# A change to a kernel

A Trainium2 kernel in raw Bass. Each change is traced through the code before it is run; then its result is given, and at the end why.

## The inputs

From the reference program:

~~~python
kernel_name = 'mk_adj_resnorm_d4_adj_r2_ae16e1'
~~~

The reference program's inputs, by name, type and shape:

~~~text
x: float32 [16, 512, 128]
adj: float32 [512, 512]
L0_gnn_alpha_train: float32 [512]
L0_gnn_w: float32 [128, 128]
L0_gnn_d: float32 [128]
L0_gnn_fc_in_w: float32 [128, 128]
L0_gnn_fc_in_b: float32 [128]
L1_gnn_W1: float32 [256, 128]
L1_gnn_b1: float32 [256]
L1_gnn_g1: float32 [256]
L1_gnn_be1: float32 [256]
L1_gnn_W2: float32 [128, 256]
L1_gnn_b2: float32 [128]
L1_gnn_g2: float32 [128]
L1_gnn_be2: float32 [128]
L2_gnn_W: float32 [128, 384]
L3_gnn_W: float32 [128, 128]
L3_gnn_a: float32 [256, 1]
~~~

## The kernel

This version passes the check below. Parts that the changes do not touch are left out, as marked.

~~~python
from contextlib import ExitStack
from math import factorial
import concourse.bass as bass
from concourse import mybir
F32 = mybir.dt.float32
F32R = mybir.dt.float32r
BF16 = mybir.dt.bfloat16
ALU = mybir.AluOpType
ACT = mybir.ActivationFunctionType
AX = mybir.AxisListType
P = 128
B, N, D = 16, 512, 128
NT = N // P
STEPS = 8
DT = 1.0 / STEPS
BABY = 3
H, HD = 4, D // 4
CH = 256 // P
EPS = 1e-5
MASKED = -1.0e30
CREDIT = 2
def after(b, per, k=None):
# ... lines 23 to 33 left out
def setup_constants(nc, ctx, m, ins, bank):
    def sb(name, shape, dt=F32):
        return ctx.enter_context(nc.sbuf_tensor(name, shape, dt))
    m.X = sb("X", [P, B, NT, D])
    m.ident = sb("ident", [P, P])
    m.identb = sb("identb", [P, P], BF16)
    m.neg_half = sb("neg_half", [P, 16])
    m.mask_ij = sb("mask_ij", [P, NT, N], BF16)
    m.mask_ji = sb("mask_ji", [P, NT, N], BF16)
    m.ah_at = nc.sbuf_base
    m.AhT = [sb("AhT_hi", [P, NT, N], F32R), sb("AhT_lo", [P, NT, N], F32R)]
# ... lines 45 to 61 left out
class Norm:
    def __init__(self, nc, ctx, m, name):
        self.m = m
        self.stats = [ctx.enter_context(nc.sbuf_tensor(f"{name}_stats{k}", [P, 4, 6], F32)) for k in range(2)]
        self.aggr = [ctx.enter_context(nc.sbuf_tensor(f"{name}_aggr{k}", [P, 4, 2], F32)) for k in range(2)]
        self.rstd = [ctx.enter_context(nc.sbuf_tensor(f"{name}_rstd{k}", [P, 4], F32)) for k in range(2)]
# ... lines 68 to 70 left out
        self.s_stats, self.s_aggr, self.s_eps, self.s_rstd, self.s_x = (
            ctx.enter_context(nc.semaphore(f"{name}_{x}")) for x in ("stats", "aggr", "eps", "rstd", "x"))
# ... lines 73 to 89 left out
    def root(self, pool, i, parity):
        rstd = self.rstd[parity]
        pool.wait_ge(self.s_aggr, i * 4 + 4)
        pool.wait_ge(self.s_x, (i - 1) * 4)
        hold(pool, self.gate)
        pool.tensor_scalar(rstd[:], self.aggr[parity][:, :, 1], EPS, 1.0, ALU.add, ALU.mult).then_inc(self.s_eps, 1)
        pool.wait_ge(self.s_eps, i + 1)
        pool.tensor_tensor(rstd[:], rstd[:], self.m.neg_half[:, 0:4], ALU.pow).then_inc(self.s_rstd, 1)
# ... lines 98 to 121 left out
def layer0(nc, m, ins, bank):
    GB = 2
    groups = B // GB
    with ExitStack() as own:
        def sb(name, shape, dt=F32):
            return own.enter_context(nc.sbuf_tensor(name, shape, dt))
        sems = []
        def sem(name):
            sems.append(nc.alloc_semaphore("l0_" + name))
            return sems[-1]
# ... lines 132 to 140 left out
        G = [sb(f"G{k}", [P, BABY, NT, GB * D]) for k in range(2)]
# ... lines 142 to 144 left out
        norm = Norm(nc, own, m, "n0")
        A = sb("A", [P, NT, N])
        L = nc.alloc_sbuf_tensor_at("L", [P, NT, N], F32, offset=z_at)
# ... lines 148 to 157 left out
        RV = in_G("RV", [P, 9, D])
# ... lines 159 to 162 left out
        wT = in_G("wT", [P, D])
        wTs = in_G("wTs", [P, D])
        bB = in_G("bB", [P, P])
        ones = in_G("ones", [P, P])
        dY = in_G("dY", [P, NT, P])
        junk = in_G("junk", [P, N])
        junkA = nc.alloc_sbuf_tensor_at("junkA", [P, N], F32, offset=m.ah_at)
        junkB = nc.alloc_sbuf_tensor_at("junkB", [P, P], F32, offset=m.ah_at + 4 * N)
        d_col = sb("d_col", [P, 1])
# ... lines 172 to 178 left out
        deg = sb("deg", [P, 4, NT])
        dinv = sb("dinv", [P, NT])
        c_c, c_d = col[:, 0, :], col[:, 1, :]
        a_in = [sem(f"a_in{t}") for t in range(NT)]
# ... lines 183 to 189 stand in the diff
        t_LT = sem("t_LT"); c_LT = sem("c_LT"); v_LT = sem("v_LT")
        p_Lh = sem("p_Lh"); p_Ll = sem("p_Ll"); v_Ll = sem("v_Ll")
        t_L2 = sem("t_L2"); c_L2 = sem("c_L2"); v_L2 = sem("v_L2")
        t_L3 = sem("t_L3"); c_L3 = sem("c_L3"); v_L3 = sem("v_L3")
        c_Y1 = sem("c_Y1"); p_dY = sem("p_dY"); t_Yr = sem("t_Yr"); v_Y2 = sem("v_Y2"); v_bias = sem("v_bias")
        v_cs = sem("v_cB_scaled")
        c_rs = sem("c_row_sums"); t_AT = sem("t_AT"); c_AT = sem("c_AT"); v_mji = sem("v_mji"); v_mij = sem("v_mij")
        v_deg = sem("v_deg"); v_dg = sem("v_diag"); p_dinv = sem("p_dinv"); v_As = sem("v_As")
        t_Ah = sem("t_Ah"); c_Ah = sem("c_Ah"); v_Ah = sem("v_Ah")
# ... lines 199 to 211 left out
        psum_y, psum_g, psum_h = bank[0:3], bank[3:5], bank[5:7]
        P_of = [p[:].rearrange("p (g i) d -> p g i d", i=BABY) for p in Pj]
        block = own.enter_context(nc.Block())
        STAGE = dict(h=0, y=0, g=0, z=1, p=1, n=1, a=1, N=2, A=2)
        def order(text):
            items = []
            for word in text.split():
                what, k = (word[:2], int(word[2:])) if word[0] in "#" else (word, sum(w == word for w, _ in items))
                items.append((what, k))
# ... lines 221 to 235 stand in the diff
            return [(RV[:, 0:4], first[0][:, 0:4 * D]), (RV[:, 4:8], first[1][:, 0:4 * D]), (RV[:, 8:9], last)]
        Q_BANKS = powers_bank((bank[3], bank[4]), bank[7][:, 0:D])
        C_BANKS = powers_bank((bank[3], bank[4]), bank[7][:, 0:D])
        LT_BANKS = bank[3:7]
        RV_FIRST = (8, 7, 6, 4, 0)
        RV_SCALES = ((1.0,), (1.0,), (1.0 / 2,), (1.0 / 6, 1.0 / 3), (1.0 / 70, 1.0 / 35, 1.0 / 15, 1.0 / 5))
        @block.sync
        def _(sp):
            for t in range(NT):
                sp.dma_start(A[:, t], ins["adj"][t * P:t * P + P]).then_inc(a_in[t], 16)
            for bb in range(GB):
                sp.dma_start(Xf[bb][:], ins["x"][bb].rearrange("(t p) d -> p t d", p=P)).then_inc(x_st[bb], 16)
            for b in range(0, B, 4):
                sp.dma_start(m.X[:, b:b + 4].rearrange("p b t d -> p (b t) d"),
                             ins["x"][b:b + 4].rearrange("b (t p) d -> p (b t) d", p=P)).then_inc(x_in, 16)
            sp.wait_ge(x_in, 16 * (B // 4))
            with sp.Fori(1, groups) as g:
                for bb in range(GB):
                    b = g * GB + bb
                    sp.wait_ge(x_lo, after(b - 2, 1))
                    hold(sp, gate)
                    sp.wait_ge(y_ps, after(b - 2, BABY, 1))
                    hold(sp, gate)
                    sp.dma_start(Xf[bb][:], batch_of(m.X, b)).then_inc(x_st[bb], 16)
        @block.scalar
        def _(act):
            with nc.allow_non_contiguous_dma(reason="512 words once"):
                act.dma_start(al[:], ins["L0_gnn_alpha_train"].rearrange("(t p) -> p t", p=P)).then_inc(al_in, 16)
            act.dma_start(w_sb[:], ins["L0_gnn_w"]).then_inc(w_in, 16)
            act.dma_start(d_col[:], ins["L0_gnn_d"].rearrange("(p a) -> p a", a=1)).then_inc(d_in, 16)
            act.dma_start(fc[:], ins["L0_gnn_fc_in_w"]).then_inc(fc_in, 16)
            act.dma_start(b_col[:], ins["L0_gnn_fc_in_b"].rearrange("(p a) -> p a", a=1)).then_inc(b_in, 16)
            act.sem_inc(x_hi, CREDIT)
            act.sem_inc(y_hi, CREDIT * BABY)
# ... lines 270 to 275 stand in the diff
            act.wait_ge(t_LT, 1)
            for q in range(NT):
                act.copy(LT[0][:, q], LT_BANKS[q][:]).then_inc(c_LT, 1)
            def high(dst, q, ready, done):
                act.wait_ge(ready, q + 1)
                act.copy(dst[0][:, q], psum_h[q % 2][:]).then_inc(done, 1)
            def step(s, par, alive, nth):
                for what, k in order_of(s, "ACT"):
# ... lines 284 to 316 left out
                    elif what == "#C":
                        for n, (dst, (_, src)) in enumerate(zip((cB[:, 0:4], cB[:, 4:8], cB[:, 8:9]), C_BANKS)):
                            act.wait_ge(t_cB, n + 1)
                            act.activation(flat(dst), src, ACT.Copy, scale=40320.0).then_inc(c_cB, 1)
                    elif what == "#P":
                        act.wait_ge(v_Ph, 1)
                        act.copy(flat(Pj[0][:]), flat(Pf[:])).then_inc(c_Ph, 1)
                    elif what == "#Y":
                        act.wait_ge(v_L, NT)
                        for t in range(NT):
                            act.wait_ge(c_Y1, t)
# ... lines 328 to 344 stand in the diff
            pool.memset(m.ident[:], 0.0).then_inc(pool_c, 1)
            pool.memset(ones[:], 1.0).then_inc(pool_c, 1)
            pool.wait_ge(pool_c, 1)
            pool.affine_select(out=m.ident[:], in_=m.ident[:], compare_op=ALU.not_equal, fill=1.0, base=0,
                               pattern=[[-1, P]], channel_multiplier=1).then_inc(pool_c, 1)
            pool.memset(m.neg_half[:], -0.5).then_inc(pool_c, 1)
            for j in range(9):
                pool.memset(coef[:, j:j + 1], 1.0 / factorial(j)).then_inc(pool_c, 1)
            norm.credit_pool(pool, 2)
# ... lines 354 to 362 left out
            for t in range(2):
                pool.wait_ge(p_Lh, t + 1)
                pool.tensor_tensor(Lr[1][:, t], L[:, t], Lr[0][:, t].bitcast(F32), ALU.subtract).then_inc(p_Ll, 1)
            x_low(1, 1)
            def step(s, par, alive, nth):
                if isinstance(s, int) and s == 0:
                    pool.wait_ge(c_Y1, NT)
                    for t in range(NT):
                        pool.tensor_scalar(dY[:, t], m.ident[:], Y[:, 0, t:t + 1], 1.0, ALU.mult, ALU.mult).then_inc(p_dY, 1)
# ... lines 372 to 384 stand in the diff
            dve.sem_inc(y_lo, CREDIT * BABY)
            dve.sem_inc(g_sb, CREDIT * NT)
            dve.sem_inc(z_lo, CREDIT * 2 * NT)
# ... lines 388 to 393 stand in the diff
            dve.reciprocal(col[:, 4, :], col[:, 3, :]).then_inc(v_col, 1)
            dve.wait_ge(v_col, 2)
            dve.tensor_scalar(c_c, col[:, 4, :], DT / 2, None, ALU.mult).then_inc(v_col, 1)
# ... lines 397 to 403 stand in the diff
                    dve.tensor_scalar(L[:, t], A[:, t], c_c[:, t:t + 1], None, ALU.mult).then_inc(v_Ls, 1)
                if t:
                    s = slice(t * P - P, t * P)
                    dve.wait_ge(v_Ls, t)
                    dve.scalar_tensor_tensor(out=L[:, t - 1, s], in0=m.ident[:], scalar=c_d[:, t - 1:t],
# ... lines 409 to 415 stand in the diff
            c_view = cB[:].rearrange("p (g i) d -> p g i d", i=BABY)
            def step(s, par, alive, nth):
                for what, k in order_of(s, "DVE"):
                    if what in STAGE and not alive[STAGE[what]]:
                        continue
                    if what == "y":
                        bb, i = divmod(k, BABY)
                        dve.wait_ge(y_hi, after(s * GB + bb, BABY, i + 1))
                        dve.tensor_tensor(yT[bb][i][1][:], psum_y[i][:], yT[bb][i][0][:].bitcast(F32),
# ... lines 425 to 448 left out
                    elif what in "nN":
# ... lines 450 to 453 left out
                        norm.aggregate(dve, (b + CREDIT) * 2 + u, u)
                    elif what in "aA":
                        u = "aA".index(what)
                        b = s - STAGE[what]
                        norm.apply(dve, (b + CREDIT) * 2 + u, u, four(u),
# ... lines 459 to 461 left out
                        dve.tensor_tensor(LT[1][:, k], LT_BANKS[k][:], LT[0][:, k].bitcast(F32), ALU.subtract).then_inc(v_LT, 1)
# ... lines 463 to 475 stand in the diff
                            dve.tensor_scalar(RV[:, RV_FIRST[k] + n], bank[7][:, n * D:n * D + D], f, None,
                                              ALU.mult).then_inc(v_R, 1)
                    elif what == "#P" and k < 8:
                        dve.wait_ge(c_Q, 3)
                        dve.wait_ge(v_R, 9)
                        dve.wait_ge(v_P, 7 - k)
                        dve.scalar_tensor_tensor(out=flat(Pf[:, 0:k + 1]), in0=flat(RV[:, 8 - k:9]),
                                                 scalar=DT * factorial(k), in1=flat(Pf[:, 0:k + 1]),
                                                 op0=ALU.mult, op1=ALU.add).then_inc(v_P, 1)
                    elif what == "#P" and k == 8:
# ... lines 486 to 490 left out
                        dve.tensor_tensor(Pf[:, 0], Pf[:, 0], m.ident[:], ALU.add).then_inc(v_Ph, 1)
# ... lines 492 to 498 left out
                    elif what == "#c":
# ... lines 500 to 512 stand in the diff
                        if k == 1:
                            dve.wait_ge(c_cB, 3)
                            dve.wait_ge(pool_c, 13)
                            dve.tensor_tensor(cB[:], cB[:], coef[:].rearrange("p (j a) -> p j a", a=1).broadcast_to([P, 9, D]),
                                              ALU.mult).then_inc(v_cs, 1)
# ... lines 518 to 522 left out
                        for t in range(NT):
                            dve.scalar_tensor_tensor(out=bias[:, t], in0=c_view[:, :, k], scalar=Y[:, k - 1, t:t + 1],
                                                     in1=c_view[:, :, 0] if k == 1 else bias[:, t],
                                                     op0=ALU.mult, op1=ALU.add).then_inc(v_bias, 1)
                        if k == 2:
                            dve.wait_ge(v_bias, 2 * NT)
                    elif what == "#i":
                        dve.tensor_scalar(flat(m.mask_ij[:]), flat(A[:]), 0.0, MASKED, ALU.is_equal, ALU.mult).then_inc(v_mij, 1)
                        for t in range(NT):
                            dve.wait_ge(v_dg, t)
# ... lines 533 to 539 stand in the diff
                        dve.scalar_tensor_tensor(out=deg[:, 2], in0=deg[:, 1], scalar=1.0, in1=deg[:, 3], op0=ALU.add,
                                                 op1=ALU.add).then_inc(v_deg, 1)
                    elif what == "#D":
                        dve.wait_ge(t_AT, NT)
                        dve.wait_ge(v_mij, 1)
                        for t in range(NT):
                            s_ = slice(t * P, t * P + P)
                            dve.tensor_tensor(A[:, t, s_], A[:, t, s_], m.ident[:], ALU.add).then_inc(v_As, 1)
                        dve.wait_ge(v_As, NT)
                        dve.wait_ge(p_dinv, 1)
                        for t in range(NT):
# ... lines 551 to 557 stand in the diff
        @block.tensor
        def _(pe):
# ... lines 560 to 562 left out
            def turn(src, q, out, done):
                for t in range(NT):
                    last = pe.transpose(out[:, t * P:t * P + P], src[:, t, q * P:q * P + P], m.ident[:])
                last.then_inc(done, 1)
# ... lines 567 to 580 left out
            def step(s, par, alive, nth):
                for what, k in order_of(s, "PE"):
                    if what in STAGE and not alive[STAGE[what]]:
                        continue
                    if what == "y":
# ... lines 586 to 588 left out
                        if i == 0:
                            pe.wait_ge(x_st[bb], s * 16 + 16)
                            for t in range(NT):
                                last = pe.transpose(psum_y[0][:, t * P:t * P + P], Xf[bb][:, t], m.ident[:])
                        else:
# ... lines 594 to 599 stand in the diff
                                    pe.wait_ge(v_LT, q + 1)
                                last = three_pass(pe, psum_y[i][:], [h[:, q] for h in Xr[bb]], [h[:, q] for h in mat],
# ... lines 602 to 615 left out
                    elif what == "p":
                        t = k % NT
                        if k == 0 and isinstance(s, int) and s == 1:
# ... lines 619 to 621 left out
                        for q in range(NT):
                            last = three_pass(pe, psum_h[k % 2][:, 0:GB * D], [h[:, q, t * P:t * P + P] for h in L3T],
# ... lines 624 to 630 stand in the diff
                        pe.wait_ge(v_R, 9 - n)
                        pe.matmul(bank[7][:, 0:(8 - n) * D], RV[:, n], flat(RV[:, n:8]), start=True, stop=True).then_inc(t_R, 1)
                    elif what == "#Q":
                        pe.wait_ge(v_R, 9)
                        pe.wait_ge(fc_in, 16)
                        for n, (rv, out) in enumerate(Q_BANKS):
# ... lines 637 to 649 left out
                    elif what == "#c":
                        pe.wait_ge(v_L2, NT)
                        if k >= 2:
# ... lines 653 to 674 stand in the diff
def split(dve, high, low, src, s_high, n_high, s_low):
    dve.tensor_copy(high, src).then_inc(s_high, 1)
# ... lines 677 to 682 stand in the diff
        def sb(name, shape, dt=F32):
            return own.enter_context(nc.sbuf_tensor(name, shape, dt))
# ... lines 685 to 696 left out
def layer1_first(nc, m, ins, bank, W1T, W2T, par1, par2, Hb, st1):
    with ExitStack() as own:
        def sb(name, shape, dt=F32):
            return own.enter_context(nc.sbuf_tensor(name, shape, dt))
        def sem(name):
            return own.enter_context(nc.semaphore(name))
# ... lines 703 to 707 left out
        w_in = sem("w_in"); par_in = sem("par_in")
        w_ps = sem("w_in_psum"); w_sb = sem("w_out"); w_hi = sem("w_high"); w_lo = sem("w_low")
# ... lines 710 to 715 stand in the diff
            sp.dma_start(w1[:], ins["L1_gnn_W1"].rearrange("(c p) d -> p c d", p=P)).then_inc(w_in, 16)
            sp.dma_start(flat(w2[:]), ins["L1_gnn_W2"]).then_inc(w_in, 16)
            with nc.allow_non_contiguous_dma(reason="a few hundred words once"):
                for k, n in enumerate(("b1", "g1", "be1")):
# ... lines 720 to 727 stand in the diff
                act.sem_inc(s, CREDIT)
            act.sem_inc(h_sb, CREDIT * CH)
            def step(s, par, alive, nth):
                if alive[0]:
                    act.wait_ge(a_ps, after(s - 2, 1))
                    act.copy(flat(Xr[par][0][:]), batch_flat(m.X, s)).then_inc(x_hi, 1)
                if alive[1]:
                    b = s - 1
                    act.wait_ge(a_ps, after(b, 1))
                    act.wait_ge(h_ps, after(b - 2, CH))
                    act.copy(agT[1 - par][0][:], bank[1 - par][:]).then_inc(a_hi, 1)
                if alive[2]:
                    b = s - 2
                    act.wait_ge(par_in, 6 * 16)
                    for c in range(CH):
                        act.wait_ge(h_ps, after(b, CH, c + 1))
                        act.activation(Hb[:, c, bass.ds(b, 1)].rearrange("p a n -> p (a n)"),
                                       bank[2 + 2 * par + c][:], ACT.Identity,
                                       bias=par1[:, 0, c:c + 1]).then_inc(h_sb, 1)
            pairs(act, B, 3, step)
        @block.vector
        def _(dve):
# ... lines 750 to 752 left out
            def weights():
                dve.wait_ge(w_ps, 2 * CH)
                for k, w in enumerate((wf, W2T)):
# ... lines 756 to 761 stand in the diff
                    dve.tensor_tensor(flat(Xr[par][1][:]), batch_flat(m.X, s), flat(Xr[par][0][:].bitcast(F32)),
                                      ALU.subtract).then_inc(x_lo, 1)
                if alive[1]:
                    if isinstance(s, int) and s == 1:
# ... lines 766 to 777 left out
        def _(pe):
# ... lines 779 to 805 left out
def batch_norm_affine(nc, m, name, st, par, aff, channels):
    with ExitStack() as own:
# ... lines 808 to 811 left out
        root = own.enter_context(nc.semaphore(f"{name}_root"))
        out = own.enter_context(nc.semaphore(f"{name}_out"))
        block = own.enter_context(nc.Block())
        @block.vector
        def _(dve):
            for c in range(channels):
                dve.bn_aggr(mv[:, c], st[:, c].rearrange("p b s -> p (b s)")).then_inc(agg, 1)
            dve.wait_ge(root, 2)
            dve.tensor_tensor(aff[:, 0], ve[:], par[:, 1], ALU.mult).then_inc(out, 1)
            dve.wait_ge(out, 1)
            dve.tensor_tensor(ms[:], mv[:, :, 0], aff[:, 0], ALU.mult).then_inc(out, 1)
            dve.wait_ge(out, 2)
            dve.tensor_tensor(aff[:, 1], par[:, 2], ms[:], ALU.subtract).then_inc(out, 1)
        @block.gpsimd
        def _(pool):
            pool.wait_ge(agg, channels)
            pool.tensor_scalar(ve[:], mv[:, :, 1], EPS, 1.0, ALU.add, ALU.mult).then_inc(root, 1)
            pool.wait_ge(root, 1)
            pool.tensor_tensor(ve[:], ve[:], m.neg_half[:, 0:channels], ALU.pow).then_inc(root, 1)
def layer1_second(nc, m, bank, W2T, par2, Hb, aff1, O, st2):
    with ExitStack() as own:
        hf = [own.enter_context(nc.sbuf_tensor(f"hf{k}", [P, CH, N], F32)) for k in range(2)]
        relu = own.enter_context(nc.semaphore("relu"))
        o_ps, o_sb, o_st = (own.enter_context(nc.semaphore(f"o_{x}")) for x in ("in_psum", "out", "stats"))
        block = own.enter_context(nc.Block())
        @block.scalar
        def _(act):
            act.sem_inc(relu, CREDIT * CH)
            def step(s, par, alive, nth):
                act.wait_ge(o_ps, after(s - 2, 1))
                for c in range(CH):
                    act.activation(hf[par][:, c], Hb[:, c, bass.ds(s, 1)].rearrange("p a n -> p (a n)"), ACT.Relu,
                                   scale=aff1[:, 0, c:c + 1], bias=aff1[:, 1, c:c + 1]).then_inc(relu, 1)
            pairs(act, B, 1, step)
        @block.vector
        def _(dve):
            dve.sem_inc(o_sb, CREDIT)
            def step(s, par, alive, nth):
                if alive[0]:
                    dve.wait_ge(o_ps, after(s, 1))
                    dve.tensor_scalar(O[:, bass.ds(s, 1)].rearrange("p a n -> p (a n)"), bank[par][:],
                                      par2[:, 0, 0:1], None, ALU.add).then_inc(o_sb, 1)
                if alive[1]:
                    b = s - 1
                    dve.wait_ge(o_sb, after(b, 1))
                    dve.bn_stats(st2[:, 0, bass.ds(b, 1)].rearrange("p a n -> p (a n)"),
                                 O[:, bass.ds(b, 1)].rearrange("p a n -> p (a n)")).then_inc(o_st, 1)
            pairs(dve, B, 2, step)
        @block.tensor
        def _(pe):
            pe.sem_inc(o_ps, CREDIT)
            def step(s, par, alive, nth):
                pe.wait_ge(o_sb, after(s - 2, 1))
                for c in range(CH):
                    pe.wait_ge(relu, after(s, CH, c + 1))
                    last = pe.matmul(bank[par][:], W2T[:, c], hf[par][:, c], start=(c == 0), stop=(c == CH - 1))
                last.then_inc(o_ps, 1)
            pairs(pe, B, 1, step)
def staged(text):
    return [(word.split(":")[0], int(word.split(":")[1])) for word in text.split()]
def layer2(nc, m, ins, bank, wide):
    SCALE = float(HD) ** -0.5
    TILES = H * NT
    EXPS = H * 2
    with ExitStack() as own:
        def sb(name, shape, dt=F32):
# ... lines 878 to 892 stand in the diff
        mx = [sb(f"mx{k}", [P, TILES]) for k in range(2)]
        neg_row = [sb(f"neg_row{k}", [2 * NT, P], F32R) for k in range(2)]
        late = [sb(f"prob{h}", [P, NT, N]) for h in (2, 3)]
        prob = [[nc.alloc_sbuf_tensor_at(f"prob0{h}", [P, NT, N], F32, offset=m.ah_at + h * NT * N * 4)
# ... lines 897 to 903 stand in the diff
        r = sb("rb", [P, NT, D])
        on = sb("on", [P, N])
# ... lines 906 to 912 stand in the diff
        k_ps = sem("k_in_psum"); k_hi = sem("k_high"); k_lo = sem("k_low")
        v_ps = sem("v_in_psum"); v_c = sem("v_out")
        stacked = [sem(f"stacked{h}") for h in range(H)]
# ... lines 916 to 918 left out
        row_in = [sem(f"row_in{h}") for h in range(H)]
# ... lines 920 to 926 left out
        block = own.enter_context(nc.Block())
# ... lines 928 to 935 left out
        def released(name, b):
            return {"x": (x_c, after(b, 1)), "q": (q_lo, after(b, 1)), "k": (k_lo, after(b, 1)),
                    "v": (v_c, after(b, 1)), "n": (n_row[0], after(b, 1)), "m": (n_row[1], after(b, 1)),
                    "D0": (d_c, after(b, 1)), "V0": (o_c, after(b, 1)), "d": (rcp, after(b, 1)),
                    "o": (o_n, after(b, 1)), "T": (res1, after(b, 1))}[name]
        def run(eng, items, act_on):
            depth = 1 + max(back for _, back in items)
# ... lines 943 to 945 left out
                        act_on(name, s - back, (par + back) % 2, s, alive)
# ... lines 947 to 956 stand in the diff
            def transfer(name, b, bp, s, alive):
                h = int(name[2])
                sp.wait_ge(t_ps, after(b - 1, H, h + 1))
                hold(sp, gate)
                if name[0] == "d":
                    sp.wait_ge(n_row[h // 2], after(b, 1))
                    hold(sp, gate)
                    sp.dma_start(q_st[3 * HD:3 * HD + 1, h].bitcast(F32).rearrange("a (t p) -> a t p", p=P),
                                 neg_row[h // 2][h % 2 * NT:h % 2 * NT + NT].bitcast(F32)).then_inc(row_in[h], 16)
                else:
# ... lines 967 to 970 left out
                    for g, (q, k) in enumerate(((Q_HI, K_HI), (Q_HI, K_LO), (Q_LO, K_HI))):
                        sp.dma_start(qk_st[g * HD:(g + 1) * HD, :, h].bitcast(F32),
                                     qkT[bp][h * HD:(h + 1) * HD, q:k + 1:k - q].bitcast(F32)).then_inc(stacked[h], 16)
            run(sp, SP_ORDER, transfer)
        @block.gpsimd
        def _(pool):
            for s in (x_f, x_lo, o_r):
                pool.sem_inc(s, CREDIT)
# ... lines 979 to 989 stand in the diff
                elif name == "g2":
                    norm.root_and_shift(pool, b + CREDIT, bp)
# ... lines 992 to 1012 left out
        def _(act):
# ... lines 1014 to 1022 left out
            def work(name, b, bp, s, alive):
                if name == "N":
                    act.wait_ge(b_ps, after(b - 1, 1))
                    hold(act, gate)
                    act.activation(on[:], m.O[:, bass.ds(b, 1)].rearrange("p a n -> p (a n)"), ACT.Identity,
                                   scale=m.aff2[:, 0, 0:1], bias=m.aff2[:, 1, 0:1]).then_inc(bn, 1)
# ... lines 1029 to 1052 left out
                elif name[0] == "E":
# ... lines 1054 to 1062 left out
                    act.activation(flat(prob[bp][h][:, 2 * half:2 * half + 2]), wide[half][:], ACT.Exp,
                                   scale=SCALE).then_inc(t_exp, 1)
# ... lines 1065 to 1074 left out
                elif name == "f":
                    act.wait_ge(av, after(b, NT))
                    act.wait_ge(o_ps, after(b - 1, 1))
                    act.copy(oT[:], ring["V0"][:]).then_inc(o_c, 1)
            run(act, ACT_ORDER, work)
        @block.vector
        def _(dve):
            for s in (res1, q_lo, k_lo, rcp, o_n):
                dve.sem_inc(s, CREDIT)
# ... lines 1084 to 1091 stand in the diff
                    dve.wait_ge(x_ps, after(b - 2, 1))
                    dve.wait_ge(x_f, after(b - 2, 1))
# ... lines 1094 to 1107 left out
                elif name[0] == "u":
                    k = int(name[1])
                    pair, i = divmod(k, NT)
                    for hh in range(2):
# ... lines 1112 to 1118 left out
                        dve.tensor_tensor_reduce(out=junk[hh][:], in0=bank[4 + hh][:], in1=m.mask_ij[:, i],
                                                 scale=1.0, scalar=3.0 * MASKED, op0=ALU.add, op1=ALU.max,
                                                 accum_out=mx[bp][:, col:col + 1]).then_inc(s_mx, 1)
# ... lines 1122 to 1134 left out
                elif name == "b":
                    dve.wait_ge(o_r, after(b, 1))
                    norm.statistics(dve, b + CREDIT, bp, r)
                    norm.aggregate(dve, b + CREDIT, bp)
            run(dve, DVE_ORDER, work)
        @block.tensor
        def _(pe):
            for s in (b_ps, x_ps, q_ps, k_ps, v_ps, n_ps[0], n_ps[1], o_ps, d_ps):
                pe.sem_inc(s, CREDIT)
            pe.sem_inc(s_ps, CREDIT * TILES)
# ... lines 1145 to 1153 stand in the diff
                at = [name for name, _ in RING].index(item)
                for then, live, (name, back) in turns[at + len(RING) - 1::-1]:
# ... lines 1156 to 1158 left out
            def work(name, b, bp, s, alive):
                out = ring.get(name)
# ... lines 1161 to 1242 left out
def layer3(nc, m, ins, bank, out):
    SLOPE = 0.2
    with ExitStack() as own:
        def sb(name, shape, dt=F32):
            return own.enter_context(nc.sbuf_tensor(name, shape, dt))
        def sem(name):
            return own.enter_context(nc.semaphore(name))
# ... lines 1250 to 1252 left out
        ones = sb("ones3", [P, P])
# ... lines 1254 to 1268 left out
        norm = Norm(nc, own, m, "n3")
        w_in = sem("w_in"); const = sem("const"); wt_ps = sem("WT_in_psum"); wt_c = sem("WT_out")
# ... lines 1271 to 1288 left out
        block = own.enter_context(nc.Block())
        STAGE = dict(x=0, w=0, j=0, i=0, m=0, c=0, g=0, l=0, e=1, E=1, a=2, d=2, r=2, b=2, B=2)
        ORDER = []
        for what in "a a x a a d r r d r r e e w w e e j i E E b m B m m l m c l c l l g c".split():
            ORDER.append((what, sum(w == what for w, _ in ORDER)))
        @block.sync
        def _(sp):
            sp.dma_start(WX[:, 0:D], ins["L3_gnn_W"]).then_inc(w_in, 16)
            with nc.allow_non_contiguous_dma(reason="256 words once"):
                sp.dma_start(a_sb[:], ins["L3_gnn_a"].rearrange("(k p) a -> p (k a)", p=P)).then_inc(w_in, 16)
            sp.wait_ge(w_in, 32)
            for k in range(2):
                sp.sem_inc(stored[k], 16)
            def step(s, par, alive, nth):
                if alive[0]:
                    sp.wait_ge(norm.s_x, after(s, 4))
                    hold(sp, gate)
                    sp.dma_start(out[bass.ds(s, 1)].rearrange("a (t p) d -> p (a t) d", p=P),
                                 r[par][:]).then_inc(stored[par], 16)
            pairs(sp, B, 1, step)
            for k in range(2):
                sp.wait_ge(stored[k], 16 + 16 * (B // 2))
        @block.gpsimd
        def _(pool):
            pool.sem_inc(x_f, CREDIT)
            norm.credit_pool(pool)
            norm.credit_apply(pool)
            for n, ap in enumerate((ones[:], onesb[:], Wh[0][:, :, D:D + 1], Wh[1][:, :, D:D + 1])):
                pool.wait_ge(const, n)
                pool.memset(ap, 1.0).then_inc(const, 1)
            pool.wait_ge(const, 4)
            def step(s, par, alive, nth):
                if alive[0]:
                    pool.wait_ge(x_ps, after(s - 2, 1))
                    if alive[3]:
                        pool.wait_ge(norm.s_x, after(s - 4, 4))
                    pool.tensor_copy(flat(Xf[par][:]), batch_flat(m.X, s)).then_inc(x_f, 1)
                if alive[3]:
                    b = s - 3
                    pool.wait_ge(x_f, after(s if alive[0] else B - 1, 1))
                    norm.root(pool, b + CREDIT, 1 - par)
                    norm.apply(pool, b + CREDIT, 1 - par, r[1 - par], lambda k: r[1 - par][:, k])
            pairs(pool, B, 4, step)
# ... lines 1332 to 1507 left out
        bank = [w[:, k * 512:k * 512 + 512] for w in wide for k in range(2)]
# ... lines 1509 to 1524 left out
    arrays, ins = {}, {}
# ... lines 1526 to 1528 left out
        ins[name] = nc.dram_tensor(f"in_{name}_dram", a.shape, mybir.dt.from_np(a.dtype), kind="ExternalInput").ap()
# ... lines 1530 to 1533 left out
~~~

## The check

Each version is built for the chip and then run in the instruction-level simulator with its race detector on. The run must end, and the outputs must be finite and agree with the reference within bounds. A version can fail by a data race, a semaphore race, a deadlock, NaN or inf, wrong values, a read of memory that it has not written, or a refusal by the build. The simulator fills memory that was never written with NaN and refuses most reads of bytes that still belong to an earlier tile.

## Change 1, to the kernel above

~~~diff
--- before.py
+++ after.py
@@ -183,7 +183,7 @@
         al_in = sem("al_in"); w_in = sem("w_in"); d_in = sem("d_in"); b_in = sem("b_in"); fc_in = sem("fc_in")
         x_in = sem("x_in")
         pool_c = sem("pool_c"); ident_b = sem("ident_b")
-        exp_a = sem("exp_a"); v_col = sem("v_col"); v_Ls = sem("v_L_scaled"); v_L = sem("v_L"); v_dc = sem("v_dc"); v_wT = sem("v_wT")
+        exp_a = sem("exp_a"); v_col = sem("v_col"); v_Ls = sem("v_L_scaled"); v_L = sem("v_L"); v_dc = sem("v_dc"); c_wT = sem("c_wT")
         t_wT = sem("t_wT"); t_R = sem("t_R"); v_R = sem("v_R"); t_Q = sem("t_Q"); c_Q = sem("c_Q")
         c_bB = sem("c_bB"); t_cB = sem("t_cB"); c_cB = sem("c_cB")
         v_P = sem("v_P"); v_Ph = sem("v_P_scaled"); c_Ph = sem("c_Ph"); v_Pl = sem("v_Pl")
@@ -221,15 +221,25 @@
             return items
         ORDER = order("h h y z z N y z z y A p p g p g g p g y z z y z z y p p g g n p p g g a")
         FIRST = {
-            "PE": order("y #R1 y #q0 #R2 #q1 #R3 #q2 #R4 #q3 #Q0 #C0 y y #c0 y #Y0 #c1 y #c2 #c3 g g g g g g g g"),
-            "ACT": order("y #B0 y #q0 #q1 #q2 #q3 #Q0 #C0 y #Y0 y #c0 #P0 y #c1 y #c2 #c3"),
-            "DVE": order("#l0 #R0 #l1 y #l2 #l3 #R1 #k2 #k3 y #q0 #R2 #q1 #R3 #q2 #R4 #q3 #P7 #P6 #P5 y #P4 #P3 y #c0 "
-                         "#P2 #P1 #P0 #P8 y #c1 #P9 #Y0 y #b1 #c2 #b2 #c3 g g g g g g g g"),
+            "PE": order("y #R1 y #R2 #q0 #R3 #q1 #Y0 #R4 #q2 #Q0 #q3 #C0 y y #c0 y #c1 y #c2 #c3 g g g g g g g g"),
+            "ACT": order("y #Y0 y #q0 #q1 #B0 #q2 #Q0 #q3 #C0 y y #c0 y #P0 #c1 y #c2 #c3"),
+            "DVE": order("#l0 #l1 y #l2 #l3 #R1 #k2 #k3 y #R2 #q0 #R3 #q1 #Y0 #R4 #q2 #P7 #P6 #q3 #P5 #P4 #P3 y #P2 #P1 y "
+                         "#c0 #P0 #P8 #b1 y #c1 #P9 y #b2 #c2 #c3 g g g g g g g g"),
         }
-        SECOND = order("h h #t0 #m0 y z z N y #t1 #m1 z z y #t2 #m2 A p #t3 #m3 p g #i0 p g g p g y #D0 #A0 z z y #A1 z z y "
-                       "p p #A2 g g n p p #A3 g g a")
+        SECOND = {
+            "PE": ORDER,
+            "ACT": order("h h y z z N y z z y A p p g p g g p g #s0 y z z y z z y p p g g n p p g g a"),
+            "DVE": order("h h y z z N y z z y A p p g #i0 p g g p g y z z y z z y p p g g n p p g g a"),
+        }
+        LAST = {
+            "PE": order("#t0 #t1 #t2 #t3 p p p p #A0 #A1 #A2 #A3 p p p p"),
+            "ACT": order("z z z z #t0 #t1 #t2 #t3 z z z z #A0 #A1 #A2 #A3"),
+            "DVE": order("z z N z z A #m0 #m1 p p #m2 #m3 #G0 p p #D0 z z z z #A0 p #A1 p #A2 p #A3 p n a"),
+        }
         def order_of(s, engine):
-            return FIRST[engine] if isinstance(s, int) and s == 0 else SECOND if isinstance(s, int) and s == 1 else ORDER
+            if not isinstance(s, int):
+                return ORDER
+            return {0: FIRST[engine], 1: SECOND[engine], groups: LAST[engine]}.get(s, ORDER)
         def four(u):
             return zf[:, 2 * u:2 * u + 2].rearrange("p t (b d) -> p (t b) d", b=GB)
         def powers_bank(first, last):
@@ -270,6 +280,10 @@
             act.sem_inc(z_hi, CREDIT * 2 * NT)
             act.wait_ge(al_in, 16)
             act.activation(ea[:], al[:], ACT.Exp, scale=-1.0).then_inc(exp_a, 1)
+            act.wait_ge(t_wT, 1)
+            act.copy(wT[:], bank[7][:, 0:D]).then_inc(c_wT, 1)
+            act.wait_ge(v_dc, 2)
+            act.activation(wTs[:], bank[7][:, 0:D], ACT.Copy, scale=d_col[:]).then_inc(c_wT, 1)
             for k in range(GB):
                 act.wait_ge(x_st[k], 16)
                 act.copy(flat(Xr[k][0][:]), flat(Xf[k][:])).then_inc(x_hi, 1)
@@ -328,17 +342,18 @@
                             act.activation(junk[:], L[:, t], ACT.Copy, accum_out=Y[:, 0, t:t + 1]).then_inc(c_Y1, 1)
                     elif what == "#t":
                         act.wait_ge(t_AT, k + 1)
+                        act.wait_ge(c_rs, NT)
                         act.wait_ge(c_AT, k)
-                        act.activation(junkA[:], bank[7][:], ACT.Copy, accum_out=deg[:, 3, k:k + 1]).then_inc(c_AT, 1)
-                    elif what == "#i":
+                        act.activation(junkA[:], bank[k][:], ACT.Copy, accum_out=deg[:, 3, k:k + 1]).then_inc(c_AT, 1)
+                    elif what == "#s":
+                        act.wait_ge(t_L3, NT)
                         for t in range(NT):
-                            act.wait_ge(c_AT, NT)
                             act.wait_ge(c_rs, t)
                             act.activation(junkA[:], A[:, t], ACT.Copy, accum_out=deg[:, 0, t:t + 1]).then_inc(c_rs, 1)
                     elif what == "#A":
                         act.wait_ge(p_dinv, 1)
                         act.wait_ge(t_Ah, k + 1)
-                        act.activation(m.AhT[0][:, k], bank[7][:], ACT.Copy, scale=dinv[:, k:k + 1]).then_inc(c_Ah, 1)
+                        act.activation(m.AhT[0][:, k], bank[k][:], ACT.Copy, scale=dinv[:, k:k + 1]).then_inc(c_Ah, 1)
             pairs(act, groups, 3, step)
         @block.gpsimd
         def _(pool):
@@ -372,13 +387,13 @@
                 elif alive[0]:
                     for k in range(GB):
                         x_low(k, s * GB + k)
-                if isinstance(s, int) and s == 1:
+                if alive[2]:
+                    for u in range(2):
+                        norm.root(pool, (s - 2 + CREDIT) * 2 + u, u)
+                if isinstance(s, int) and s == groups:
                     pool.wait_ge(v_deg, 2)
                     pool.wait_ge(pool_c, 4)
                     pool.tensor_tensor(dinv[:], deg[:, 2], m.neg_half[:, 0:NT], ALU.pow).then_inc(p_dinv, 1)
-                if alive[2]:
-                    for u in range(2):
-                        norm.root(pool, (s - 2 + CREDIT) * 2 + u, u)
             pairs(pool, groups, 3, step)
         @block.vector
         def _(dve):
@@ -388,6 +403,9 @@
             dve.sem_inc(h_sb, CREDIT * 2 * NT)
             norm.credit_dve(dve, 2)
             norm.credit_apply(dve, 2)
+            dve.wait_ge(pool_c, 3)
+            dve.tensor_copy(RV[:, 8], m.ident[:]).then_inc(v_R, 1)
+            dve.tensor_copy(m.identb[:], m.ident[:]).then_inc(ident_b, 1)
             dve.wait_ge(exp_a, 1)
             dve.tensor_scalar(col[:, 3, :], ea[:], 1.0, None, ALU.add).then_inc(v_col, 1)
             dve.wait_ge(v_col, 1)
@@ -397,7 +415,6 @@
             dve.wait_ge(v_col, 3)
             dve.tensor_scalar(c_d, c_c, -1.0, 1.0 - DT, ALU.mult, ALU.add).then_inc(v_col, 1)
             dve.wait_ge(v_col, 4)
-            dve.wait_ge(pool_c, 3)
             for t in range(NT + 1):
                 if t < NT:
                     dve.wait_ge(a_in[t], 16)
@@ -409,7 +426,8 @@
                                              in1=L[:, t - 1, s], op0=ALU.mult, op1=ALU.add).then_inc(v_L, 1)
             dve.wait_ge(d_in, 16)
             dve.tensor_scalar(d_col[:], d_col[:], 0.0, 1.0, ALU.max, ALU.min).then_inc(v_dc, 1)
-            dve.tensor_copy(m.identb[:], m.ident[:]).then_inc(ident_b, 1)
+            dve.wait_ge(v_dc, 1)
+            dve.tensor_scalar(d_col[:], d_col[:], DT, None, ALU.mult).then_inc(v_dc, 1)
             def low(mat, q, high_done, done):
                 dve.wait_ge(high_done, q + 1)
                 dve.tensor_tensor(mat[1][:, q], psum_h[q % 2][:], mat[0][:, q].bitcast(F32), ALU.subtract).then_inc(done, 1)
@@ -463,13 +481,6 @@
                     elif what == "#k":
                         dve.wait_ge(p_Lh, k + 1)
                         dve.tensor_tensor(Lr[1][:, k], L[:, k], Lr[0][:, k].bitcast(F32), ALU.subtract).then_inc(v_Ll, 1)
-                    elif what == "#R" and k == 0:
-                        dve.wait_ge(t_wT, 1)
-                        dve.tensor_copy(wT[:], bank[7][:, 0:D]).then_inc(v_wT, 1)
-                        dve.wait_ge(v_dc, 1)
-                        dve.wait_ge(v_wT, 1)
-                        dve.tensor_scalar(wTs[:], wT[:], d_col[:], DT, ALU.mult, ALU.mult).then_inc(v_wT, 1)
-                        dve.tensor_copy(RV[:, 8], m.ident[:]).then_inc(v_R, 1)
                     elif what == "#R":
                         dve.wait_ge(t_R, k)
                         for n, f in enumerate(RV_SCALES[k]):
@@ -500,13 +511,13 @@
                         low(L3T, k, c_L3, v_L3)
                     elif what == "#m":
                         dve.wait_ge(c_AT, k + 1)
-                        dve.tensor_scalar(m.mask_ji[:, k], bank[7][:], 0.0, MASKED, ALU.is_equal,
+                        dve.tensor_scalar(m.mask_ji[:, k], bank[k][:], 0.0, MASKED, ALU.is_equal,
                                           ALU.mult).then_inc(v_mji, 1)
                     elif what == "#Y":
                         dve.wait_ge(t_Yr, 1)
                         for t in range(NT):
                             dve.wait_ge(v_Y2, t)
-                            dve.tensor_tensor_reduce(out=dY[:].rearrange("p t d -> p (t d)"), in0=bank[7][:], in1=L[:, t],
+                            dve.tensor_tensor_reduce(out=dY[:].rearrange("p t d -> p (t d)"), in0=psum_y[2][:], in1=L[:, t],
                                                      scale=1.0, scalar=0.0, op0=ALU.mult, op1=ALU.add,
                                                      accum_out=Y[:, 1, t:t + 1]).then_inc(v_Y2, 1)
                     elif what == "#b":
@@ -533,7 +544,9 @@
                             dve.tensor_tensor_reduce(out=junkB[:], in0=A[:, t, t * P:t * P + P], in1=m.ident[:], scale=1.0,
                                                      scalar=0.0, op0=ALU.mult, op1=ALU.add,
                                                      accum_out=diag[:, t:t + 1]).then_inc(v_dg, 1)
+                    elif what == "#G":
                         dve.wait_ge(v_dg, NT)
+                        dve.wait_ge(c_AT, NT)
                         dve.wait_ge(c_rs, NT)
                         dve.tensor_tensor(deg[:, 1], deg[:, 0], diag[:], ALU.subtract).then_inc(v_deg, 1)
                         dve.wait_ge(v_deg, 1)
@@ -551,7 +564,7 @@
                             dve.tensor_scalar(A[:, t], A[:, t], dinv[:, t:t + 1], None, ALU.mult).then_inc(v_As, 1)
                     elif what == "#A":
                         dve.wait_ge(c_Ah, k + 1)
-                        dve.scalar_tensor_tensor(out=m.AhT[1][:, k], in0=bank[7][:], scalar=dinv[:, k:k + 1],
+                        dve.scalar_tensor_tensor(out=m.AhT[1][:, k], in0=bank[k][:], scalar=dinv[:, k:k + 1],
                                                  in1=m.AhT[0][:, k].bitcast(F32), op0=ALU.mult,
                                                  op1=ALU.subtract).then_inc(v_Ah, 1)
             pairs(dve, groups, 3, step)
@@ -594,6 +607,7 @@
                             pe.wait_ge(x_lo, after(b, 1))
                             if i == 2 and isinstance(s, int) and s == 0:
                                 pe.wait_ge(v_L2, NT)
+                                pe.wait_ge(v_Y2, NT)
                             mat = (None, LT, L2T)[i]
                             for q in range(NT):
                                 if k == 1 and isinstance(s, int) and s == 0:
@@ -624,7 +638,7 @@
                                               [h[:, q] for h in z], start=(q == 0), stop=(q == NT - 1))
                         last.then_inc(h_ps, 1)
                     elif what == "#R" and k == 1:
-                        pe.wait_ge(v_wT, 2)
+                        pe.wait_ge(c_wT, 2)
                         pe.matmul(bank[7][:, 0:D], wTs[:], wT[:], start=True, stop=True).then_inc(t_R, 1)
                     elif what == "#R":
                         n = RV_FIRST[k - 1]
@@ -653,22 +667,16 @@
                             pe.wait_ge(v_L3, k - 1)
                         times_L(k, L2T, t_L3)
                     elif what == "#t":
-                        pe.wait_ge(v_Y2, NT)
-                        if k:
-                            pe.wait_ge(v_mji, k)
-                        turn(A, k, bank[7], t_AT)
+                        turn(A, k, bank[k], t_AT)
                     elif what == "#Y":
-                        pe.wait_ge(c_cB, 3)
                         pe.wait_ge(p_dY, NT)
                         for t in range(NT):
-                            last = pe.matmul(bank[7][:, t * P:t * P + P], ones[:], dY[:, t], start=True, stop=True)
+                            last = pe.matmul(psum_y[2][:, t * P:t * P + P], ones[:], dY[:, t], start=True, stop=True)
                         last.then_inc(t_Yr, 1)
                     elif what == "#A":
                         pe.wait_ge(v_As, 2 * NT)
-                        pe.wait_ge(v_mji, NT)
-                        if k:
-                            pe.wait_ge(v_Ah, k)
-                        turn(A, k, bank[7], t_Ah)
+                        pe.wait_ge(v_mji, k + 1)
+                        turn(A, k, bank[k], t_Ah)
             pairs(pe, groups, 3, step)
     nc.clear_and_free_semaphores(sems)
     nc.all_engine_barrier()
@@ -677,6 +685,11 @@
     dve.wait_ge(s_high, n_high)
     return dve.tensor_tensor(low, src, high.bitcast(F32), ALU.subtract).then_inc(s_low, 1)
 def layer1(nc, ctx, m, ins, bank):
+    m.W2 = ctx.enter_context(nc.sbuf_tensor("W", [P, 3 * D], F32))
+    m.Wr = [ctx.enter_context(nc.sbuf_tensor(f"Wr{h}", [P, 2 * D], F32R)) for h in range(2)]
+    m.ones_hd = ctx.enter_context(nc.sbuf_tensor("ones_hd", [P, HD], F32))
+    m.qk_st = ctx.enter_context(nc.sbuf_tensor("qk_st", [P, 2, H, N], F32R))
+    m.mask_q = ctx.enter_context(nc.sbuf_tensor("mask_q", [P, NT, N], BF16))
     m.O = ctx.enter_context(nc.sbuf_tensor("O", [P, B, N], F32))
     m.aff2 = ctx.enter_context(nc.sbuf_tensor("aff2", [P, 2, 1], F32))
     with ExitStack() as own:
@@ -710,6 +723,8 @@
         x_hi = sem("x_high"); x_lo = sem("x_low")
         a_ps = sem("agg_in_psum"); a_hi = sem("agg_high"); a_lo = sem("agg_low")
         h_ps = sem("h_in_psum"); h_sb = sem("h_out"); h_st = sem("h_stats")
+        qkv_in = sem("qkv_w_in"); qkv_hi = sem("qkv_w_high"); qkv_lo = sem("qkv_w_low")
+        blocks_in = sem("mask_blocks_in"); const = sem("rows_set")
         block = own.enter_context(nc.Block())
         @block.sync
         def _(sp):
@@ -720,8 +735,21 @@
                     sp.dma_start(par1[:, k], ins[f"L1_gnn_{n}"].rearrange("(c p) -> p c", p=P)).then_inc(par_in, 16)
                 for k, n in enumerate(("b2", "g2", "be2")):
                     sp.dma_start(par2[:, k], ins[f"L1_gnn_{n}"].rearrange("(p a) -> p a", a=1)).then_inc(par_in, 16)
+            sp.dma_start(m.W2[:], ins["L2_gnn_W"]).then_inc(qkv_in, 16)
+            for j in range(NT):
+                for c in range(4):
+                    sp.dma_start(m.mask_q[32 * j:32 * j + 32, c],
+                                 m.mask_ji[32 * c:32 * c + 32, j]).then_inc(blocks_in, 16)
             sp.wait_ge(w_in, 2 * 16)
             sp.wait_ge(par_in, 6 * 16)
+            sp.wait_ge(qkv_in, 16)
+            sp.wait_ge(blocks_in, 16 * 16)
+        @block.gpsimd
+        def _(pool):
+            pool.memset(m.ones_hd[:], 1.0).then_inc(const, 1)
+            for n, (k, end, value) in enumerate(((0, P, 0.0), (1, P, 0.0), (1, 3 * HD + 1, 1.0))):
+                pool.wait_ge(const, n + 1)
+                pool.memset(m.qk_st[3 * HD:end, k].bitcast(F32), value).then_inc(const, 1)
         @block.scalar
         def _(act):
             for s in (x_hi, a_hi):
@@ -756,6 +784,8 @@
                     dve.tensor_copy(flat(w[:]), bank[7][:, k * CH * P:(k + 1) * CH * P]).then_inc(w_sb, 1)
                 dve.wait_ge(w_sb, 2)
                 split(dve, flat(W1T[0][:]), flat(W1T[1][:]), flat(wf[:]), w_hi, 1, w_lo)
+                dve.wait_ge(qkv_in, 16)
+                split(dve, m.Wr[0][:], m.Wr[1][:], m.W2[:, 0:2 * D], qkv_hi, 1, qkv_lo)
             def step(s, par, alive, nth):
                 if alive[0]:
                     dve.wait_ge(x_hi, after(s, 1))
@@ -878,15 +908,12 @@
             return own.enter_context(nc.sbuf_tensor(name, shape, dt))
         def sem(name):
             return own.enter_context(nc.semaphore(name))
-        W = sb("W", [P, 3 * D])
-        Wr = [sb(f"Wr{h}", [P, 2 * D], F32R) for h in range(2)]
-        ones = sb("ones_hd", [P, HD])
+        W, Wr, ones, qk_st, mask_q = m.W2, m.Wr, m.ones_hd, m.qk_st, m.mask_q
         Xf = [sb(f"Xb{k}", [P, NT, D]) for k in range(2)]
         xT = [sb(f"xT{k}", [P, N]) for k in range(2)]
         xTr = [sb(f"xT_{h}", [P, N], F32R) for h in ("hi", "lo")]
         qkT = [sb(f"qkT{k}", [P, 4, N], F32R) for k in range(2)]
         Q_LO, Q_HI, K_HI, K_LO = range(4)
-        qk_st = sb("qk_st", [P, 2, H, N], F32R)
         q_st, k_st = qk_st[:, 0], qk_st[:, 1]
         v = [sb(f"v{k}", [P, NT, D]) for k in range(2)]
         junk = [sb(f"junk{k}", [P, N], BF16) for k in range(2)]
@@ -897,7 +924,6 @@
                  for h in range(2)] + late,
                 [sb(f"prob1{h}", [P, NT, N]) for h in range(2)] + late]
         half_sum = [sb(f"half_sum{h}", [P, 2, N]) for h in range(H)]
-        mask_q = sb("mask_q", [P, NT, N], BF16)
         oT = sb("oT", [P, N])
         denT = sb("denT", [P, N])
         rec = sb("rec", [P, NT, H, 1])
@@ -906,7 +932,6 @@
         norm1 = Norm(nc, own, m, "n1")
         norm = Norm(nc, own, m, "n2")
         bn = sem("bn_applied"); b_ps = sem("bn_turned"); res1 = sem("residual1")
-        w_in = sem("w_in"); mask_in = sem("mask_in"); w_hi = sem("w_high"); w_lo = sem("w_low"); const = sem("const")
         x_f = sem("x_in_place")
         x_ps = sem("x_turned"); x_hi = sem("xT_high"); x_c = sem("xT_out"); x_lo = sem("xT_low")
         q_ps = sem("q_in_psum"); q_hi = sem("q_high"); q_lo = sem("q_low")
@@ -947,10 +972,6 @@
             pairs(eng, B, depth, step)
         @block.sync
         def _(sp):
-            sp.dma_start(W[:], ins["L2_gnn_W"]).then_inc(w_in, 16)
-            for j in range(NT):
-                for c in range(4):
-                    sp.dma_start(mask_q[32 * j:32 * j + 32, c], m.mask_ji[32 * c:32 * c + 32, j]).then_inc(mask_in, 16)
             for h in range(H):
                 sp.sem_inc(row_in[h], CREDIT * 16)
                 sp.sem_inc(stacked[h], CREDIT * STACKED)
@@ -979,11 +1000,6 @@
             pool.sem_inc(h_sum, CREDIT * H)
             for n in (norm1, norm):
                 n.credit_pool(pool)
-            pool.memset(ones[:], 1.0).then_inc(const, 1)
-            for n, (buf, end, value) in enumerate(((q_st, P, 0.0), (k_st, P, 0.0), (k_st, 3 * HD + 1, 1.0))):
-                pool.wait_ge(const, n + 1)
-                pool.memset(buf[3 * HD:end].bitcast(F32), value).then_inc(const, 1)
-            pool.wait_ge(const, 4)
             def work(name, b, bp, s, alive):
                 if name == "g1":
                     norm1.root_and_shift(pool, b + CREDIT, bp)
@@ -1084,8 +1100,6 @@
             dve.sem_inc(s_mx, CREDIT * TILES)
             norm1.credit_dve(dve)
             norm.credit_dve(dve)
-            dve.wait_ge(w_in, 16)
-            split(dve, Wr[0][:], Wr[1][:], W[:, 0:2 * D], w_hi, 1, w_lo)
             def work(name, b, bp, s, alive):
                 if name == "R":
                     dve.wait_ge(b_ps, after(b, 1))
@@ -1145,9 +1159,6 @@
             pe.sem_inc(t_ps, CREDIT * H)
             pe.sem_inc(dn, CREDIT * 2)
             pe.sem_inc(av, CREDIT * NT)
-            pe.wait_ge(const, 4)
-            pe.wait_ge(w_lo, 1)
-            pe.wait_ge(mask_in, 16 * 16)
             def wait_for_bank(s, alive, item):
                 was = [True] * len(alive) if not isinstance(s, int) else [0 <= s - 1 - k < B for k in range(len(alive))]
                 turns = [(s - 1, was, i) for i in RING] + [(s, alive, i) for i in RING]
~~~

### Trace

1. The diff, hunk by hunk.
 - Semaphore `v_wT` becomes `c_wT`.
 - `FIRST` is reordered, `SECOND` is split per engine, and `LAST` is new for `s == groups` (8).
 - ACT's preamble writes `wT` and `wTs` from bank 7.
 - ACT `#t`/`#A` read `bank[k]`; `#s` replaces `#i`.
 - Pool runs the roots before `dinv`, and `dinv` moves to step 8.
 - DVE's preamble copies `RV[:, 8]` and `identb`, and `d_col` is multiplied by `DT`.
 - DVE `#R0` is gone. `#m`, `#A` use `bank[k]`, `#Y` uses `psum_y[2]` (bank 2), and `#G` is split from `#i`.
 - PE `y` waits for `v_Y2`, and `#R1` waits for `c_wT`. `#t` loses all waits, `#Y` loses `c_cB`, and `#A` waits for `v_mji >= k + 1`.
 - Layer 1 takes over `W`, `Wr`, `ones_hd`, `qk_st` and `mask_q` from layer 2, with their setup.

2. The `wT` path. ACT waits for `t_wT >= 1`, copies bank 7, waits for `v_dc >= 2`, and copies again with `scale=d_col[:]`. DVE clips `d_col` (`v_dc` 1), waits, and multiplies by `DT` (`v_dc` 2). Before, the product was `wT * d_col * DT`; now it is `wT * (d_col * DT)`, equal up to rounding. A per-partition scale with Copy is legal for ACTIVATE. PE `#R1` overwrites bank 7 only after `pe.wait_ge(c_wT, 2)`, so that bank closes.

3. `v_R` count. The preamble copy of ident gives 1, after `pool_c >= 3` (memset, memset, affine_select). `#R1` to `#R4` add 1, 1, 2, 4, total 9. PE waits `9 - n` for n = 7, 6, 4: 2, 3, 5. Each wait also covers DVE's previous read of bank 7.

4. Can step 0 deadlock?
 - PE runs y0 R1 y1 R2 q0 R3 q1 Y0 R4 q2 Q0 q3 C0 y2 y3 c0 y4 c1 y5 c2 c3.
 - Y0 needs `p_dY` 4, from Pool after `c_Y1` 4, from ACT's `#Y0` after `v_L` 4: all earlier in their queues.
 - DVE's `#Y0` follows q1 and precedes R4, in step with PE. P7 needs `c_Q` 3; ACT's `#Q0` precedes q3, as on PE.
 - DVE's P8 comes before ACT's `#P0` is needed. ACT's c0 and y4 need PE's c0 and y4, which do not need `c_Ph`. DVE's c1 follows ACT's P0, and P9 follows both.
 - `pool_c` 13 is 4 + 9. No cycle among the printed waits.

5. Bank 2 for `#Y`. The first `y` with i = 2 is y2, after `#Y0`. It waits for `v_Y2 >= NT`, so DVE's reads of bank 2 are done. That also orders the last reads of `L` before ACT writes the aliased z buffers in step 1, since y2 precedes the z work.

6. PE `#Y` no longer waits for `c_cB` 3. Do the first `g` matmuls hit banks 3 and 4 while ACT reads `C_BANKS`? DVE's `#b1` does `dve.wait_ge(c_cB, 3)` and now stands before `#P9`, whose low half of P the `g` products use. The wait for it in PE's `g` is left out, but the operand needs one; likely closed.

7. `#i0` in step 1 writes `junkB` inside `AhT_hi`, and `#s0` writes `junkA`. Should Lr lie there (its placement is left out), ACT has `t_L3 >= NT`, and DVE's `#c3` waited for `c_L3`, which follows `t_L3`. Later, `#A` writes AhT after `p_dinv`, which needs `v_deg` 2 and hence `c_AT` and `c_rs` 4. Closed.

8. Pool at s = 8. The roots of group 6 come first; DVE's N and A of group 6 precede `#G0`, so A gets its root. Then `dinv` waits for `v_deg` 2. DVE's `#D0` waits for `p_dinv`. DVE's final `a` belongs to group 7, whose root is in Pool's step 9, after `dinv`; its `s_x` wait of (18 - 1) * 4 = 68 is met by A of group 6. No cycle. The words of `LAST` count 8 `p` on PE and DVE and 8 `z` on ACT and DVE.

9. PSUM in `LAST`. PE starts step 8 with t0, t1, t2, t3. The whole handler is `turn(A, k, bank[k], t_AT)`, and `turn` has only transposes and `last.then_inc(done, 1)`. The old waits are gone. So t0..t3 write banks 0, 1, 2, 3 as soon as PE reaches them.
 - Banks 0 to 2 are `psum_y`. The `g` products of group 7 in step 7 consume both halves of every y, so PE must have had `y_lo`, which DVE raises after reading the bank and after `y_hi`. Closed.
 - Bank 3 is `psum_g[0]`, from `psum_y, psum_g, psum_h = bank[0:3], bank[3:5], bank[5:7]`. What orders t3 behind the last read of it?

10. Following bank 3. `ORDER` ends `p p g g n p p g g a`: g has k = 0..7, two banks, with g6 and g7 the last PE work of step 7. `g` is in no ACT list of `FIRST`, while DVE has 8, so DVE evacuates them. PE's `g` handler is left out, but a wait before g6 can only cover earlier evacuations, since its own data does not yet exist, and one before g7, which writes the other bank, likely does not cover g6's. No PE word follows g7 in step 7, and at s = 8 the h, y, g words are absent. The first wait that implies group 7's evacuation is in `p`, through z, and `p` stands after t3. DVE's `g` reads of step 7, near the end of its queue there, are therefore likely concurrent with t3's write of all 512 columns of bank 3. PE's own order says nothing about DVE's read. The Trainium skill's PSUM page says that such a pair on one bank and quadrant raises an error and needs a semaphore guard by bank.

11. Could t0..t2 hide it? They carry no wait, so they give only time, 12 transposes. DVE may be well behind, since at the end of step 7 it also has p, n and g words. The body of `pairs` is left out; nothing printed suggests a barrier between the loop and its tail, and the semaphore counts run on across it.

12. `#A k` rewrites `bank[k]` after `v_mji >= k + 1`, and `#m` waits for `c_AT`, so both readers of the first turn are done. `v_As` 8 orders A. Closed.

13. Layer 1. Pool's memsets of rows 96..127, then row 96 of the k half, are chained 1, 2, 3. `mask_q` gets 16 DMAs, awaited as `16 * 16`; `mask_ji` is complete after layer 0's barrier. `Wr` is split after `qkv_in`. Extra live space in layer 1 is about 24 KiB: X 32, masks and AhT 24, O 32, Hb 64 and this make about 176 KiB before the small stage buffers, under 208 KiB as far as can be formed.

14. Weighing. Orders, counts and aliases close on the printed lines. The open place is t3 on bank 3 against DVE's evacuation of group 7's last `g` tile there, left without a wait once `#t` lost its chain and moved off bank 7. The forecast is a race on PSUM bank 3 at step 8, with the unseen `g` handler and `pairs` as the remaining doubt.

Verdict before the run: it fails with a data race (chance of passing: 32 in 100).

### Result

The version failed with a data race.

~~~text
PsumBankConflict: PSUM bank conflict (core 0): PE WRITE(wide1) and the earlier DVE READ(wide1) both use PSUM bank 3, partitions 0-31, and nothing orders them: the earlier instruction is DVE instruction #450 and engine PE is only synchronized with DVE instructions through #439.
Prior Instruction I-1436 : DVE TensorTensor wait:S[l0_g_in_psum]>=R[DVE_tmp_1433] out=[dt.float32@G1_set+640:[[3072, 128], [1024, 3], [1, 128]]] in=[dt.float32@wide1_set+512:[[1024, 128], [1, 384]], dt.float32@bias_field_set+768:[[1536, 128], [1, 384]]] op=AluOpType.add  update:S[l0_g_out]++1
Current Instruction I-2893 :  PE Matmult out=[dt.float32@wide1_set+512:[[1024, 128], [1, 128]]] in=[dt.float32@ident_set:[[128, 128], [1, 128]], dt.float32@A_set+384:[[2048, 128], [1, 128]]] start_tensor_calc=True stop_tensor_calc=True is_transpose=True tile_size=(128, 128) tile_position=(0, 0) 
~~~

## Trying a fix

Step 10 found this fault. PE's Matmult I-2893 is t3's transpose; DVE I-1436, instruction #450, is g6 of group 7 reading bank 3. PE has seen only #439. PE must wait on `g_sb`, which DVE raises after that read.

~~~diff
--- before.py
+++ after.py
@@ -668,4 +668,6 @@
                         times_L(k, L2T, t_L3)
                     elif what == "#t":
+                        if k == 3:
+                            pe.wait_ge(g_sb, after(B - 1, NT))
                         turn(A, k, bank[k], t_AT)
                     elif what == "#Y":
~~~

`g_sb` starts at `CREDIT * NT` = 8 and likely gains NT per batch, so `after(B - 1, NT)` is likely 72, its final value. DVE's last `g` words precede its step 8 work and need only earlier PE work, so no cycle arises. The doubts are the left-out `after` and `g` handler, where too high a count would deadlock, and a race in step 8 or layer 1 that this stop hid. Chance of passing: 84 in 100.

The patched version passed the check.

The pass shows that `g_sb` reaches the awaited count and that the wait orders t3. It fits the guess at the left-out `after` but does not prove the exact value 72, since a count that only covers g6 should pass as well. No chip ran the patched version. The patch cures the fault and gives up only t3's harmless overlap with DVE's add of g7, in bank 4. "PE must wait on `g_sb`" is too strong: by the printed lines bank 7 was last used in step 0, so moving t3 and its readers there would likely do too. A count that stops at g6 should also do, since t3 leaves g7's bank 4 alone.

## Why change 1 failed

The rule is in the message and on the Trainium skill's PSUM page: two engines on one bank and quadrant need a semaphore guard. Before the change `#t` turned into `bank[7]`, behind `v_Y2` and `v_mji`, so it never met the g banks. A chip that overlaps the two accesses raises `PSUM_COLLISION` and mostly reads wrong data (not run).

The trace in hindsight. The forecast was right. Step 10 decided it, with the right bank and engines; the message's G1+640 = 2·256 + 128 fits g6. A clause of step 8 is false: the wait of 68 "is met by A of group 6". By the printed indices `A` of group 6 is i = 17, and (18 - 1) * 4 = 68 is likely reached with i = 16, the `a` of group 6 in step 7; `A` serves root 19, which waits for 72. No cycle follows either way. Steps 9 and 10 rested on PE's left-out `g` handler, step 11 on the unseen `pairs`. The message settles both for bank 3: nothing orders the pair. The pass of the patched version supports the closings on deadlock, `psum_y[2]`, `dinv` and layer 1's space in the simulator.

To carry over. When PSUM work moves to another bank and its waits are dropped, find the last reader of each new bank at that point in the schedule, and a wait on the writing engine that covers, directly or through other waits, that reader's final tile in the bank, not just earlier ones.
